# A change to a kernel

A Trainium2 kernel in Tile. Each change is traced through the code before it is run; then its result is given, and at the end why.

## The kernel

This version passes the check below. Parts that the changes do not touch are left out, as marked.

~~~python
import math
from contextlib import ExitStack
import concourse.bass as bass
import concourse.tile as tile
from concourse import mybir
from concourse._compat import with_exitstack
from concourse.masks import make_identity
F32 = mybir.dt.float32
BF16 = mybir.dt.bfloat16
I32 = mybir.dt.int32
U8 = mybir.dt.uint8
AF = mybir.ActivationFunctionType
OP = mybir.AluOpType
PSUM = bass.MemoryType.PSUM
P = 128
NEG0 = -1e9
NEG1 = -1e30
EPS_HEAD = 1e-6
EPS = 1e-5
LOW = 1e-30
HIGH = 1e20
@with_exitstack
def fast_path(
    ctx: ExitStack,
    tc: tile.TileContext,
    x: bass.AP,
    adj: bass.AP,
    w0: bass.AP,
    a_src: bass.AP,
    a_dst: bass.AP,
    bias0: bass.AP,
    lng0: bass.AP,
    lnb0: bass.AP,
    gamma1: bass.AP,
    beta1: bass.AP,
    gamma2: bass.AP,
    beta2: bass.AP,
    w1: bass.AP,
    b1: bass.AP,
    w2: bass.AP,
    b2: bass.AP,
    out: bass.AP,
    ok: bass.AP,
):
    nc = tc.nc
    B, N, D = x.shape
    H0, _, HO = w0.shape
    T = a_src.shape[2]
    DFF = w1.shape[1]
    H1 = 8
    HD = D // H1
    NB = N // P
    DC = D // P
    FC = DFF // P
# ... lines 55 to 102 stand in the diff
        return t
    bias0_r = rows(bias0, "bias0_r")
    lng0_r = rows(lng0, "lng0_r")
    lnb0_r = rows(lnb0, "lnb0_r")
    g1_r = rows(gamma1, "g1_r")
    be1_r = rows(beta1, "be1_r")
    g2_r = rows(gamma2, "g2_r")
    be2_r = rows(beta2, "be2_r")
    b2_r = rows(b2, "b2_r")
    w1_sb = const.tile([P, DC, DFF], F32, name="w1_sb")
    nc.scalar.dma_start(w1_sb, w1.rearrange("(c p) f -> p c f", p=P))
    w2_sb = const.tile([P, FC, D], F32, name="w2_sb")
# ... lines 115 to 131 stand in the diff
        t = two.tile([P, D], F32, name="na")
# ... lines 133 to 264 stand in the diff
            tiles = [ps_s.tile([P, 2, HALF], F32, name="ps") for _ in range(2)]
            for e in range(QUAD):
                q = e * HD
                nc.tensor.matmul(
                    tiles[e // 2][:, e % 2, :],
                    nT[q : q + HD, quad, keys],
                    nT[q : q + HD, quad, cols],
                    start=True,
                    stop=False,
                )
            for e in range(QUAD):
                nc.tensor.matmul(tiles[e // 2][:, e % 2, :], identb, negm[:, jb, cols], start=False, stop=True)
            ps = []
            for t in tiles:
                p = three.tile([P, 2, HALF], F32, name="p")
                nc.scalar.activation(p, t, AF.Exp, scale=SCALE1)
                ps.append(p)
            return ps
        def products(acc, ps, quad, jb):
            for pair in range(2):
                for e in range(2):
                    nc.tensor.matmul(
                        acc[pair][e * VW : (e + 1) * VW, :],
                        v1[:, jb, quad * QUAD + pair * 2 + e, :],
                        ps[pair][:, e, :],
                        start=jb == 0,
                        stop=jb == NB - 1,
                    )
        for n in range(NH):
            oT = one.tile([P, H1 // 2, HALF], F32, name="oT")
            for quad in range(H1 // QUAD):
                acc = [ps_o.tile([P, HALF], F32, name="po") for _ in range(2)]
                ps = scores(n, quad, 0)
                for jb in range(NB):
                    now = ps
                    if jb + 1 < NB:
                        ps = scores(n, quad, jb + 1)
                    products(acc, now, quad, jb)
                for pair in range(2):
                    nc.vector.tensor_copy(oT[:, quad * 2 + pair, :], acc[pair])
            for q in range(BPH):
                k = n * BPH + q
                pt = ps_t.tile([P, H1 // 2, P], F32, name="pt")
# ... lines 308 to 318 stand in the diff
        nc.vector.tensor_mul(o, av[:, :, 0:HD], rinv[:, :, None].to_broadcast([P, H1, HD]))
        of = o.rearrange("p h e -> p (h e)")
        nc.gpsimd.tensor_add(of, of, x1[:, k, :])
        nc.gpsimd.tensor_add(xs[:, k, :], x1[:, k, :], b2_r)
        nc.gpsimd.tensor_add(xs[:, k, :], xs[:, k, :], of)
        y = two.tile([P, 1, D], F32, name="y")
        norm_affine(y[:, 0, :], of, g2_r, be2_r)
        pt = ps_t.tile([P, BPH, P], F32, name="pt")
# ... lines 327 to 332 stand in the diff
            hid = one.tile([P, FC, HALF], F32, name="big")
            for f in range(FC):
                ph = ps_s.tile([P, HALF], F32, name="ps")
                for c in range(DC):
                    nc.tensor.matmul(
                        ph, w1_sb[:, c, f * P : (f + 1) * P], yT[:, c, cols], start=c == 0, stop=c == DC - 1
                    )
                nc.scalar.activation(hid[:, f, :], ph, AF.Gelu, bias=b1_sb[:, f : f + 1], scale=1.0)
            for q in range(BPH):
                k = n * BPH + q
                po = ps_o.tile([P, D], F32, name="po")
                for f in range(FC):
                    nc.tensor.matmul(
                        po, hid[:, f, q * P : (q + 1) * P], w2_sb[:, f, :], start=f == 0, stop=f == FC - 1
                    )
                z = two.tile([P, D], F32, name="z")
# ... lines 349 to 416 stand in the diff
    tc: tile.TileContext,
    x: bass.AP,
    adj: bass.AP,
    w0: bass.AP,
    a_src: bass.AP,
    a_dst: bass.AP,
    bias0: bass.AP,
    lng0: bass.AP,
    lnb0: bass.AP,
    gamma1: bass.AP,
    beta1: bass.AP,
    gamma2: bass.AP,
    beta2: bass.AP,
    w1: bass.AP,
    b1: bass.AP,
    w2: bass.AP,
    b2: bass.AP,
    out: bass.AP,
):
    nc = tc.nc
    B, N, D = x.shape
    H0, _, HO = w0.shape
    T = a_src.shape[2]
    DFF = w1.shape[1]
    H1 = 8
    HD = D // H1
    NB = N // P
    DC = D // P
    FC = DFF // P
    HALF = 512
    NH = N // HALF
    BPH = HALF // P
    R = H0 * T
    G = 32
    SCALE1 = 1.0 / math.sqrt(HD)
    assert H0 * HO == D and R <= G and DC * P == D and NB * P == N
    const = ctx.enter_context(tc.tile_pool(name="const", bufs=1))
    one = ctx.enter_context(tc.tile_pool(name="one", bufs=1))
    two = ctx.enter_context(tc.tile_pool(name="two", bufs=2))
    three = ctx.enter_context(tc.tile_pool(name="three", bufs=3))
    small = ctx.enter_context(tc.tile_pool(name="small", bufs=4))
    ps_s = ctx.enter_context(tc.tile_pool(name="ps_s", bufs=2, space=PSUM))
    ps_t = ctx.enter_context(tc.tile_pool(name="ps_t", bufs=2, space=PSUM))
    ps_o = ctx.enter_context(tc.tile_pool(name="ps_o", bufs=2, space=PSUM))
    ident = const.tile([P, P], F32, name="ident")
    make_identity(nc, ident)
    sel = const.tile([3 * G, R], BF16, name="sel")
    nc.vector.memset(sel, 0.0)
    for g in range(3):
        nc.vector.tensor_copy(sel[g * G : g * G + R, :], ident[g * G : g * G + R, g * G : g * G + R])
    mhalf = const.tile([P, H0], F32, name="mhalf")
    nc.vector.memset(mhalf, -0.5)
    w0_sb = const.tile([P, DC, H0, HO], F32, name="w0_sb")
    for c in range(DC):
        nc.scalar.dma_start(w0_sb[:, c], w0[:, c * P : (c + 1) * P, :].rearrange("h p e -> p h e"))
    w0f = w0_sb.rearrange("p c h e -> p c (h e)")
    avec = []
    for name, src in (("asrc", a_src), ("adst", a_dst)):
        a = const.tile([P, DC, 3 * G], F32, name=name)
        nc.vector.memset(a, 0.0)
        for h in range(H0):
            c, q = divmod(h * HO, P)
            nc.scalar.dma_start(a[q : q + HO, c, h * T : (h + 1) * T], src[h])
        for g in range(1, 3):
            nc.vector.tensor_copy(a[:, :, g * G : g * G + R], a[:, :, 0:R])
        avec.append(a)
    def rows(src, name):
        t = const.tile([P, D], F32, name=name)
        nc.scalar.dma_start(t, bass.AP(tensor=src.tensor, offset=src.offset, ap=[[0, P], [1, D]]))
        return t
    bias0_r = rows(bias0, "bias0_r")
    lng0_r = rows(lng0, "lng0_r")
    lnb0_r = rows(lnb0, "lnb0_r")
    g1_r = rows(gamma1, "g1_r")
    be1_r = rows(beta1, "be1_r")
    g2_r = rows(gamma2, "g2_r")
    be2_r = rows(beta2, "be2_r")
    b2_r = rows(b2, "b2_r")
    w1_sb = const.tile([P, DC, DFF], F32, name="w1_sb")
    nc.scalar.dma_start(w1_sb, w1.rearrange("(c p) f -> p c f", p=P))
    w2_sb = const.tile([P, FC, D], F32, name="w2_sb")
    nc.scalar.dma_start(w2_sb, w2.rearrange("(c p) d -> p c d", p=P))
    b1_sb = const.tile([P, FC], F32, name="b1_sb")
    nc.scalar.dma_start(b1_sb, b1.rearrange("c p -> p c"))
    def rstd(var, eps, n):
        v = small.tile([P, n], F32, name=f"v{n}")
        nc.vector.tensor_scalar(v, var, eps, None, op0=OP.add)
        r = small.tile([P, n], F32, name=f"r{n}")
        nc.gpsimd.tensor_tensor(r, v, mhalf[:, :n], op=OP.pow)
        return r
    def normalise(dst, src):
        st = small.tile([P, 6], F32, name="st")
        nc.vector.bn_stats(st, src)
        mv = small.tile([P, 2], F32, name="mv")
        nc.vector.bn_aggr(mv, st)
        r = rstd(mv[:, 1:2], EPS, 1)
        nc.vector.tensor_scalar(dst, src, mv[:, 0:1], r, op0=OP.subtract, op1=OP.mult)
    def norm_affine(dst, src, g, b):
        t = two.tile([P, D], F32, name="na")
        normalise(t, src)
        nc.gpsimd.tensor_mul(t, t, g)
        nc.gpsimd.tensor_add(dst, t, b)
    def transpose_rows(dst, src, k):
        pt = ps_t.tile([P, BPH, P], F32, name="pt")
        for c in range(DC):
            nc.tensor.transpose(pt[:, c, :], src[:, k, c * P : (c + 1) * P], ident)
        nc.scalar.copy(dst[:, :, k * P : (k + 1) * P], pt[:, :DC, :])
    def prepare(xb):
        xT = two.tile([P, DC, N], F32, name="fT")
        for k in range(NB):
            transpose_rows(xT, xb, k)
        h = one.tile([P, NB, D], F32, name="h")
        for k in range(NB):
            ph = ps_o.tile([P, D], F32, name="po")
            for c in range(DC):
                nc.tensor.matmul(ph, xT[:, c, k * P : (k + 1) * P], w0f[:, c, :], start=c == 0, stop=c == DC - 1)
            nc.vector.tensor_copy(h[:, k, :], ph)
        hT = one.tile([P, DC, N], F32, name="big")
        for m in range(DC):
            ph = ps_s.tile([P, N], F32, name="ps")
            for n in range(NH):
                cols = slice(n * HALF, (n + 1) * HALF)
                for c in range(DC):
                    nc.tensor.matmul(
                        ph[:, cols], w0f[:, c, m * P : (m + 1) * P], xT[:, c, cols], start=c == 0, stop=c == DC - 1
                    )
            nc.scalar.copy(hT[:, m, :], ph)
        parts = []
        for name, a in zip(("es3", "ed3"), avec):
            pe = ps_s.tile([P, N], F32, name="ps")
            for n in range(NH):
                cols = slice(n * HALF, (n + 1) * HALF)
                for c in range(DC):
                    nc.tensor.matmul(pe[: 3 * G, cols], a[:, c, :], hT[:, c, cols], start=c == 0, stop=c == DC - 1)
            e3 = two.tile([3 * G, N], BF16, name=name)
            rest = one.tile([3 * G, N], F32, name="rest")
            nc.scalar.copy(e3, pe[: 3 * G, :])
            for g in (1, 2):
                s = slice(g * G, (g + 1) * G)
                nc.vector.tensor_sub(rest[s], pe[s, :], e3[s])
                nc.vector.tensor_copy(e3[s], rest[s])
            s = slice(2 * G, 3 * G)
            nc.vector.tensor_sub(rest[s], rest[s], e3[s])
            nc.vector.tensor_copy(e3[s], rest[s])
            parts.append(e3)
        return h, parts[0], parts[1]
    def masks(b, k, neg1):
        ak = two.tile([P, N], I32, name="ak")
        nc.sync.dma_start(ak, adj[b, k * P : (k + 1) * P, :])
        mt = two.tile([P, T, N], U8, name="mt")
        for t in range(T):
            nc.gpsimd.tensor_scalar(mt[:, t, :], ak, float(t + 1), None, op0=OP.is_equal)
        neg0 = two.tile([P, N], F32, name="neg0")
        nc.gpsimd.tensor_scalar(neg0, ak, 0.0, NEG0, op0=OP.is_equal, op1=OP.mult)
        nc.gpsimd.tensor_scalar(neg1[:, k, :], ak, 0.0, NEG1, op0=OP.is_le, op1=OP.mult)
        return mt, neg0
    def logits0(k, hd, es3, ed3, mt, neg0, sums):
        w = two.tile([P, N], F32, name="w")
        for t in range(T):
            yield
            r = hd * T + t
            e = ps_s.tile([P, N], F32, name="ps")
            for n in range(NH):
                cols = slice(n * HALF, (n + 1) * HALF)
                nc.tensor.matmul(
                    e[:, cols], sel[:, r : r + 1].to_broadcast([3 * G, P]), ed3[:, cols], start=True, stop=False
                )
                nc.tensor.matmul(
                    e[:, cols],
                    es3[:, k * P : (k + 1) * P],
                    sel[:, r : r + 1].to_broadcast([3 * G, HALF]),
                    start=False,
                    stop=True,
                )
            if t == 0:
                nc.vector.tensor_mul(w, e, mt[:, t, :])
            else:
                nc.vector.copy_predicated(w, mt[:, t, :], e)
        p = three.tile([P, N], F32, name="p")
        nc.vector.scalar_tensor_tensor(p, w, 0.01, w, op0=OP.mult, op1=OP.max)
        mx = small.tile([P, 1], F32, name="mx")
        nc.vector.tensor_tensor_reduce(p, p, neg0, 1.0, -3e38, OP.add, OP.max, mx)
        nmx = small.tile([P, 1], F32, name="nmx")
        nc.vector.tensor_scalar(nmx, mx, -1.0, None, op0=OP.mult)
        nc.scalar.activation(p, p, AF.Exp, bias=nmx, scale=1.0, accum_out=sums[:, hd : hd + 1])
        return p
    def after0(k, av, sums, xb, h, x1, nrm):
        rinv = small.tile([P, H0], F32, name="rinv0")
        nc.vector.reciprocal(rinv, sums)
        o = two.tile([P, H0, HO], F32, name="o")
        nc.vector.tensor_mul(o, av, rinv[:, :, None].to_broadcast([P, H0, HO]))
        of = o.rearrange("p h e -> p (h e)")
        nc.gpsimd.tensor_add(of, of, bias0_r)
        nc.vector.scalar_tensor_tensor(of, of, 0.0, h[:, k, :], op0=OP.max, op1=OP.add)
        mv = small.tile([P, H0, 2], F32, name="mv0")
        for hd in range(H0):
            st = small.tile([P, 6], F32, name="st")
            nc.vector.bn_stats(st, o[:, hd, :])
            nc.vector.bn_aggr(mv[:, hd, :], st)
        r = rstd(mv[:, :, 1], EPS_HEAD, H0)
        nc.vector.tensor_sub(o, o, mv[:, :, 0:1].to_broadcast([P, H0, HO]))
        nc.vector.tensor_mul(o, o, r[:, :, None].to_broadcast([P, H0, HO]))
        nc.gpsimd.tensor_mul(of, of, lng0_r)
        nc.gpsimd.tensor_add(of, of, lnb0_r)
        nc.gpsimd.tensor_add(of, of, xb[:, k, :])
        normalise(x1[:, k, :], of)
        norm_affine(nrm[:, k, :], x1[:, k, :], g1_r, be1_r)
    def logits1(k, hd, nT, neg1, sums, mxs):
        c, q = divmod(hd * HD, P)
        s = ps_s.tile([P, N], F32, name="ps")
        for n in range(NH):
            cols = slice(n * HALF, (n + 1) * HALF)
# ... lines 629 to 632 left out
        mx = mxs[:, hd : hd + 1]
        nc.vector.tensor_tensor_reduce(p, s, neg1[:, k, :], SCALE1, -3e38, OP.add, OP.max, mx)
        nmx = small.tile([P, 1], F32, name="nmx")
        nc.vector.tensor_scalar(nmx, mx, -1.0, None, op0=OP.mult)
        nc.scalar.activation(p, p, AF.Exp, bias=nmx, scale=1.0, accum_out=sums[:, hd : hd + 1])
        return p
    def after1(k, av, sums, mxs, x1, xs, yT):
        edge = small.tile([P, H1], F32, name="edge")
        nc.vector.tensor_scalar(edge, mxs, NEG1 / 10, None, op0=OP.is_gt)
        rinv = small.tile([P, H1], F32, name="rinv1")
# ... lines 643 to 648 left out
        of = o.rearrange("p h e -> p (h e)")
# ... lines 650 to 654 left out
        pt = ps_t.tile([P, BPH, P], F32, name="pt")
# ... lines 656 to 661 left out
            hid = one.tile([P, FC, HALF], F32, name="big")
            for f in range(FC):
                ph = ps_s.tile([P, HALF], F32, name="ps")
# ... lines 665 to 671 left out
                po = ps_o.tile([P, D], F32, name="po")
# ... lines 673 to 680 left out
    def attention(nheads, width, front, values, after):
        todo = [(k, hd) for k in range(NB) for hd in range(nheads)]
        acc, weights, turned = {}, {}, {}
        def products(k, hd):
            if hd == 0:
                acc[k] = ps_o.tile([P, nheads, width], F32, name="po")
            pT = turned.pop((k, hd))
            for j in range(NB):
                nc.tensor.matmul(
                    acc[k][:, hd, :],
                    pT[:, j, :],
                    values[:, j, hd * width : (hd + 1) * width],
                    start=j == 0,
                    stop=j == NB - 1,
                )
                if j % BPH == BPH - 1:
                    yield
            if hd == nheads - 1:
                after(k, acc.pop(k))
        def turn(k, hd):
            p = weights.pop((k, hd))
            pT = turned[k, hd] = three.tile([P, NB, P], F32, name="pT")
            for g in range(NH):
                pt = ps_t.tile([P, BPH, P], F32, name="pt")
                for q in range(BPH):
                    j = g * BPH + q
                    nc.tensor.transpose(pt[:, q, :], p[:, j * P : (j + 1) * P], ident)
                nc.scalar.copy(pT[:, g * BPH : (g + 1) * BPH, :], pt)
                yield
        def logits(k, hd):
            weights[k, hd] = yield from front(k, hd)
        stages = (logits, turn, products)
        for i in range(len(todo) + len(stages) - 1):
            running = [f(*todo[i - s]) for s, f in enumerate(stages) if 0 <= i - s < len(todo)]
            while running:
                running = [r for r in running if next(r, running) is not running]
    with tc.For_i(0, B) as b:
        xb = two.tile([P, NB, D], F32, name="xb")
        nc.sync.dma_start(xb, x[b].rearrange("(k p) d -> p k d", p=P))
        h, es3, ed3 = prepare(xb)
        neg1 = one.tile([P, NB, N], BF16, name="neg1")
        x1 = one.tile([P, NB, D], F32, name="x1")
        nrm = one.tile([P, NB, D], F32, name="nrm")
        nT = two.tile([P, DC, N], F32, name="fT")
        sums, mxs, extra = {}, {}, {}
        def front0(k, hd):
            if hd == 0:
                extra[k] = masks(b, k, neg1)
                sums[k] = small.tile([P, H0], F32, name="sums0")
            return (yield from logits0(k, hd, es3, ed3, *extra[k], sums[k]))
        def done0(k, av):
            after0(k, av, sums.pop(k), xb, h, x1, nrm)
            transpose_rows(nT, nrm, k)
        attention(H0, HO, front0, h, done0)
        xs = one.tile([P, NB, D], F32, name="xs")
        yT = two.tile([P, DC, N], F32, name="fT")
# ... lines 737 to 747 left out
def tile_two_graph_layers(ctx: ExitStack, tc: tile.TileContext, *args: bass.AP):
    nc = tc.nc
    pool = ctx.enter_context(tc.tile_pool(name="outcome", bufs=1))
    ok = pool.tile([P, 1], F32, name="ok")
    fast_path(tc, *args, ok)
    verdict = pool.tile([1, 1], I32, name="verdict")
    with tc.tile_pool(name="ps_v", bufs=1, space=PSUM) as ps_v, tc.tile_pool(name="sb_v", bufs=1) as sb_v:
        ident = sb_v.tile([P, P], F32, name="ident_v")
# ... lines 756 to 758 left out
        least = sb_v.tile([1, 1], F32, name="least")
        nc.vector.tensor_reduce(least, row, axis=mybir.AxisListType.X, op=OP.min)
# ... lines 761 to 771 left out
def kernel(**inputs):
# ... lines 773 to 783 left out
    for name in _INS:
        a = _np.ascontiguousarray(laid[name])
        arrays[f"in_{name}_dram"] = a
        args.append(nc.dram_tensor(f"in_{name}_dram", a.shape, _mybir.dt.from_np(a.dtype), kind="ExternalInput").ap())
    shape = tuple(laid["x"].shape)
    args.append(nc.dram_tensor("out_0_dram", shape, F32, kind="ExternalOutput").ap())
# ... lines 790 to 793 left out
~~~

## The check

Each version is built for the chip and then run in the instruction-level simulator with its race detector on. The run must end, and the outputs must be finite and agree with the reference within bounds. A version can fail by a data race, a semaphore race, a deadlock, NaN or inf, wrong values, a read of memory that it has not written, or a refusal by the build. The simulator fills memory that was never written with NaN and refuses most reads of bytes that still belong to an earlier tile. Tile gives a tile its slot at its first write; tiles of one tag take their slots in the order in which the code first writes them, while other ready work may be reordered; a deadlock over slots is found when the kernel is built.

## Change 1, to the kernel above

~~~diff
--- before.py
+++ after.py
@@ -55,48 +55,54 @@
     HALF = 512
     NH = N // HALF
     BPH = HALF // P
-    R = H0 * T
-    G = 32
+    Q = 32
+    PAIR = 2
+    GB = 2
     VW = 64
     SCALE1 = 1.0 / math.sqrt(HD)
-    assert H0 * HO == D and R <= G and DC * P == D and NB * P == N
+    assert H0 * HO == D and PAIR * HO == P and H0 * Q == P and DC * P == D and NB * P == N
     const = ctx.enter_context(tc.tile_pool(name="const", bufs=1))
     one = ctx.enter_context(tc.tile_pool(name="one", bufs=1))
     two = ctx.enter_context(tc.tile_pool(name="two", bufs=2))
     three = ctx.enter_context(tc.tile_pool(name="three", bufs=3))
+    eight = ctx.enter_context(tc.tile_pool(name="eight", bufs=8))
     small = ctx.enter_context(tc.tile_pool(name="small", bufs=4))
     ps_s = ctx.enter_context(tc.tile_pool(name="ps_s", bufs=2, space=PSUM))
     ps_t = ctx.enter_context(tc.tile_pool(name="ps_t", bufs=2, space=PSUM))
     ps_o = ctx.enter_context(tc.tile_pool(name="ps_o", bufs=2, space=PSUM))
     ident = const.tile([P, P], F32, name="ident")
     make_identity(nc, ident)
-    sel = const.tile([3 * G, R], BF16, name="sel")
-    nc.vector.memset(sel, 0.0)
-    for g in range(3):
-        nc.vector.tensor_copy(sel[g * G : g * G + R, :], ident[g * G : g * G + R, g * G : g * G + R])
     identb = const.tile([P, P], BF16, name="identb")
     nc.vector.tensor_copy(identb, ident)
+    spread = const.tile([P, P], F32, name="spread")
+    nc.vector.memset(spread, 0.0)
+    for h in range(H0):
+        nc.vector.memset(spread[h * Q : h * Q + 1, :], 1.0)
     v1 = const.tile([P, NB, H1, VW], F32, name="v1")
     nc.vector.memset(v1, 0.0)
     nc.vector.memset(v1[:, :, :, HD : HD + 1], 1.0)
-    okr = const.tile([P, NB * H1], F32, name="okr")
+    mhalf = const.tile([P, GB * H0], F32, name="mhalf")
+    nc.vector.memset(mhalf, -0.5)
+    NR = NB * (H1 + 2 * H0)
+    okr = const.tile([P, NR], F32, name="okr")
     nc.vector.memset(okr, 1.0)
-    mhalf = const.tile([P, H0], F32, name="mhalf")
-    nc.vector.memset(mhalf, -0.5)
-    w0_sb = const.tile([P, DC, H0, HO], F32, name="w0_sb")
+    types = const.tile([P, B * NB], F32, name="types")
+    w0e = const.tile([P, DC, D + H0], F32, name="w0e")
     for c in range(DC):
-        nc.scalar.dma_start(w0_sb[:, c], w0[:, c * P : (c + 1) * P, :].rearrange("h p e -> p h e"))
-    w0f = w0_sb.rearrange("p c h e -> p c (h e)")
-    avec = []
-    for name, src in (("asrc", a_src), ("adst", a_dst)):
-        a = const.tile([P, DC, 3 * G], F32, name=name)
-        nc.vector.memset(a, 0.0)
         for h in range(H0):
-            c, q = divmod(h * HO, P)
-            nc.scalar.dma_start(a[q : q + HO, c, h * T : (h + 1) * T], src[h])
-        for g in range(1, 3):
-            nc.vector.tensor_copy(a[:, :, g * G : g * G + R], a[:, :, 0:R])
-        avec.append(a)
+            nc.scalar.dma_start(w0e[:, c, h * HO : (h + 1) * HO], w0[h, c * P : (c + 1) * P, :])
+    wsrc = const.tile([P, DC, P], F32, name="wsrc")
+    nc.vector.memset(wsrc, 0.0)
+    for src, dst in ((a_src, wsrc.rearrange("p c (h q) -> p c h q", q=Q)[:, :, :, 0]), (a_dst, w0e[:, :, D : D + H0])):
+        a = two.tile([P, H0, HO, T], F32, name="w")
+        nc.scalar.dma_start(
+            a.rearrange("p h e t -> p (h e t)"),
+            bass.AP(tensor=src.tensor, offset=src.offset, ap=[[0, P], [1, H0 * HO * T]]),
+        )
+        for c in range(DC):
+            t = two.tile([P, H0, HO], F32, name="nrm")
+            nc.vector.tensor_mul(t, w0e[:, c, 0:D].rearrange("p (h e) -> p h e", e=HO), a[:, :, :, 0])
+            nc.vector.tensor_reduce(dst[:, c, :], t, axis=mybir.AxisListType.X, op=OP.add)
     def rows(src, name):
         t = const.tile([P, D], F32, name=name)
         nc.scalar.dma_start(t, bass.AP(tensor=src.tensor, offset=src.offset, ap=[[0, P], [1, D]]))
@@ -115,17 +121,21 @@
     nc.scalar.dma_start(w2_sb, w2.rearrange("(c p) d -> p c d", p=P))
     b1_sb = const.tile([P, FC], F32, name="b1_sb")
     nc.scalar.dma_start(b1_sb, b1.rearrange("c p -> p c"))
+    def power(src, n, name):
+        r = small.tile([P, n], F32, name=name)
+        nc.gpsimd.tensor_tensor(r, src, mhalf[:, :n], op=OP.pow)
+        return r
     def rstd(var, eps, n):
         v = small.tile([P, n], F32, name=f"v{n}")
         nc.vector.tensor_scalar(v, var, eps, None, op0=OP.add)
-        r = small.tile([P, n], F32, name=f"r{n}")
-        nc.gpsimd.tensor_tensor(r, v, mhalf[:, :n], op=OP.pow)
-        return r
-    def normalise(dst, src):
+        return power(v, n, f"r{n}")
+    def statistics(src, mv):
         st = small.tile([P, 6], F32, name="st")
         nc.vector.bn_stats(st, src)
+        nc.vector.bn_aggr(mv, st)
+    def normalise(dst, src):
         mv = small.tile([P, 2], F32, name="mv")
-        nc.vector.bn_aggr(mv, st)
+        statistics(src, mv)
         r = rstd(mv[:, 1:2], EPS, 1)
         nc.vector.tensor_scalar(dst, src, mv[:, 0:1], r, op0=OP.subtract, op1=OP.mult)
     def norm_affine(dst, src, g, b):
@@ -133,132 +143,181 @@
         normalise(t, src)
         nc.gpsimd.tensor_mul(t, t, g)
         nc.gpsimd.tensor_add(dst, t, b)
-    def transpose_rows(dst, srcs, k):
-        pt = ps_t.tile([P, BPH, P], F32, name="pt")
-        for c in range(DC):
-            nc.tensor.transpose(pt[:, c, :], srcs[c], ident)
-        nc.scalar.copy(dst[:, :, k * P : (k + 1) * P], pt[:, :DC, :])
+    def transpose_rows(dst, src, k):
+        pt = ps_t.tile([P, DC, GB, P], F32, name="pt")
+        for g in range(GB):
+            for c in range(DC):
+                nc.tensor.transpose(pt[:, c, g, :], src[:, g, c * P : (c + 1) * P], ident)
+        nc.scalar.copy(dst[:, :, k * P : (k + GB) * P], pt.rearrange("p c g q -> p c (g q)"))
     xbs = {}
     def load_x(b):
         xbs[b] = one.tile([P, NB, D], F32, name="xb")
         nc.sync.dma_start(xbs[b], x[b].rearrange("(k p) d -> p k d", p=P))
-    def prepare(xb):
-        xT = two.tile([P, DC, N], F32, name="fT")
-        for k in range(NB):
-            transpose_rows(xT, [xb[:, k, c * P : (c + 1) * P] for c in range(DC)], k)
-        h = one.tile([P, NB, D], F32, name="h")
-        for k in range(NB):
-            ph = ps_o.tile([P, D], F32, name="po")
-            for c in range(DC):
-                nc.tensor.matmul(ph, xT[:, c, k * P : (k + 1) * P], w0f[:, c, :], start=c == 0, stop=c == DC - 1)
-            nc.vector.tensor_copy(h[:, k, :], ph)
-        hT = one.tile([P, DC, N], F32, name="big")
-        for m in range(DC):
-            ph = ps_s.tile([P, N], F32, name="ps")
-            for n in range(NH):
-                cols = slice(n * HALF, (n + 1) * HALF)
-                for c in range(DC):
-                    nc.tensor.matmul(
-                        ph[:, cols], w0f[:, c, m * P : (m + 1) * P], xT[:, c, cols], start=c == 0, stop=c == DC - 1
-                    )
-            nc.scalar.copy(hT[:, m, :], ph)
-        parts = []
-        for name, a in zip(("es3", "ed3"), avec):
-            pe = ps_s.tile([P, N], F32, name="ps")
-            for n in range(NH):
-                cols = slice(n * HALF, (n + 1) * HALF)
-                for c in range(DC):
-                    nc.tensor.matmul(pe[: 3 * G, cols], a[:, c, :], hT[:, c, cols], start=c == 0, stop=c == DC - 1)
-            e3 = one.tile([3 * G, N], BF16, name=name)
-            rest = two.tile([P, N], F32, name="w")[: 3 * G]
-            nc.scalar.copy(e3, pe[: 3 * G, :])
-            for g in (1, 2):
-                s = slice(g * G, (g + 1) * G)
-                nc.vector.tensor_sub(rest[s], pe[s, :], e3[s])
-                nc.vector.tensor_copy(e3[s], rest[s])
-            s = slice(2 * G, 3 * G)
-            nc.vector.tensor_sub(rest[s], rest[s], e3[s])
-            nc.vector.tensor_copy(e3[s], rest[s])
-            parts.append(e3)
-        return h, parts[0], parts[1]
     adj_blocks = {}
     def load_adj(i):
         b, k = divmod(i, NB)
         if b < B:
-            ak = adj_blocks[i] = two.tile([P, N], I32, name="ak")
-            nc.sync.dma_start(ak, adj[b, k * P : (k + 1) * P, :])
-    def masks(b, k, neg1):
-        ak = adj_blocks.pop(b * NB + k)
-        mt = two.tile([P, T, N], U8, name="mt")
-        for t in range(T):
-            nc.gpsimd.tensor_scalar(mt[:, t, :], ak, float(t + 1), None, op0=OP.is_equal)
-        neg0 = two.tile([P, N], F32, name="neg0")
-        nc.gpsimd.tensor_scalar(neg0, ak, 0.0, NEG0, op0=OP.is_equal, op1=OP.mult)
-        edge = two.tile([P, N], BF16, name="edge")
-        nc.gpsimd.tensor_scalar(edge, ak, 0.0, None, op0=OP.is_gt)
-        pt = ps_t.tile([P, NB, P], BF16, name="pt")
-        for j in range(NB):
-            nc.tensor.transpose(pt[:, j, :], edge[:, j * P : (j + 1) * P], identb)
-        nc.scalar.activation(neg1[:, :, k * P : (k + 1) * P], pt, AF.Copy, bias=NEG1, scale=-NEG1)
-        load_adj(b * NB + k + 2)
-        return mt, neg0
-    def logits0(k, hd, es3, ed3, mt, neg0, sums):
-        w = two.tile([P, N], F32, name="w")
-        for t in range(T):
-            yield
-            r = hd * T + t
-            e = ps_s.tile([P, N], F32, name="ps")
+            ak = adj_blocks[i] = three.tile([P, N], BF16, name="ak")
+            nc.gpsimd.dma_start(ak, adj[b, k * P : (k + 1) * P, :])
+    def prepare(xb, factors):
+        xT = one.tile([P, DC, N], F32, name="xT")
+        for k in range(0, NB, GB):
+            transpose_rows(xT, xb[:, k : k + GB, :], k)
+        es = ps_s.tile([P, NH, HALF], F32, name="ps")
+        for n in range(NH):
+            for c in range(DC):
+                nc.tensor.matmul(
+                    es[:, n, :], wsrc[:, c, :], xT[:, c, n * HALF : (n + 1) * HALF], start=c == 0, stop=c == DC - 1
+                )
+        esr = two.tile([P, NH, HALF], F32, name="w")
+        nc.scalar.copy(esr, es)
+        h = one.tile([P, NB, D + H0], F32, name="h")
+        for k in range(NB):
+            ph = ps_o.tile([P, D + H0], F32, name="po")
+            for c in range(DC):
+                nc.tensor.matmul(ph, xT[:, c, k * P : (k + 1) * P], w0e[:, c, :], start=c == 0, stop=c == DC - 1)
+            nc.vector.tensor_copy(h[:, k, :], ph)
+        cb = one.tile([P, H0, N], F32, name="cb")
+        for pair in range(H0 // PAIR):
+            pbs = [ps_s.tile([P, NH, HALF], F32, name="ps") for _ in range(PAIR)]
             for n in range(NH):
-                cols = slice(n * HALF, (n + 1) * HALF)
-                nc.tensor.matmul(
-                    e[:, cols], sel[:, r : r + 1].to_broadcast([3 * G, P]), ed3[:, cols], start=True, stop=False
+                for e in range(PAIR):
+                    q = slice((pair * PAIR + e) * Q, (pair * PAIR + e + 1) * Q)
+                    nc.tensor.matmul(pbs[e][:, n, :], spread[q, :], esr[q, n, :], start=True, stop=True)
+            for e in range(PAIR):
+                nc.scalar.activation(
+                    cb[:, pair * PAIR + e, :], pbs[e].rearrange("p n q -> p (n q)"), AF.Exp, scale=0.99
                 )
-                nc.tensor.matmul(
-                    e[:, cols],
-                    es3[:, k * P : (k + 1) * P],
-                    sel[:, r : r + 1].to_broadcast([3 * G, HALF]),
-                    start=False,
-                    stop=True,
-                )
-            if t == 0:
-                nc.vector.tensor_mul(w, e, mt[:, t, :])
-            else:
-                nc.vector.copy_predicated(w, mt[:, t, :], e)
-        p = three.tile([P, N], F32, name="p")
-        nc.vector.scalar_tensor_tensor(p, w, 0.01, w, op0=OP.mult, op1=OP.max)
-        mx = small.tile([P, 1], F32, name="mx")
-        nc.vector.tensor_tensor_reduce(p, p, neg0, 1.0, -3e38, OP.add, OP.max, mx)
-        nmx = small.tile([P, 1], F32, name="nmx")
-        nc.vector.tensor_scalar(nmx, mx, -1.0, None, op0=OP.mult)
-        nc.scalar.activation(p, p, AF.Exp, bias=nmx, scale=1.0, accum_out=sums[:, hd : hd + 1])
-        return p
-    def after0(k, av, sums, xb, h, x1):
-        rinv = small.tile([P, H0], F32, name="rinv0")
-        nc.vector.reciprocal(rinv, sums)
-        o = two.tile([P, H0, HO], F32, name="o")
-        nc.vector.tensor_mul(o, av, rinv[:, :, None].to_broadcast([P, H0, HO]))
-        of = o.rearrange("p h e -> p (h e)")
-        nc.gpsimd.tensor_add(of, of, bias0_r)
-        nc.vector.scalar_tensor_tensor(of, of, 0.0, h[:, k, :], op0=OP.max, op1=OP.add)
-        mv = small.tile([P, H0, 2], F32, name="mv0")
-        for hd in range(H0):
-            st = small.tile([P, 6], F32, name="st")
-            nc.vector.bn_stats(st, o[:, hd, :])
-            nc.vector.bn_aggr(mv[:, hd, :], st)
-        r = rstd(mv[:, :, 1], EPS_HEAD, H0)
-        nc.vector.tensor_sub(o, o, mv[:, :, 0:1].to_broadcast([P, H0, HO]))
-        nc.vector.tensor_mul(o, o, r[:, :, None].to_broadcast([P, H0, HO]))
-        nc.gpsimd.tensor_mul(of, of, lng0_r)
-        nc.gpsimd.tensor_add(of, of, lnb0_r)
-        nc.gpsimd.tensor_add(of, of, xb[:, k, :])
-        normalise(x1[:, k, :], of)
-        nrm = two.tile([P, D], F32, name="nrm")
-        norm_affine(nrm, x1[:, k, :], g1_r, be1_r)
-        nc.gpsimd.tensor_copy(v1[:, k, :, 0:HD], nrm.rearrange("p (h e) -> p h e", e=HD))
-        return nrm
-    def attention1(nT, negm, x1, xs, yT):
+        ed = h[:, :, D : D + H0]
+        nc.scalar.activation(factors, ed, AF.Exp)
+        dinv = one.tile([P, NB, H0], F32, name="dinv")
+        nc.scalar.activation(dinv, ed, AF.Exp, scale=-0.99)
+        v0 = one.tile([P, NB, H0, HO], F32, name="v0")
+        for k in range(NB):
+            nc.gpsimd.tensor_mul(
+                v0[:, k],
+                h[:, k, 0:D].rearrange("p (h e) -> p h e", e=HO),
+                factors[:, k, :, None].to_broadcast([P, H0, HO]),
+            )
+        for k in range(NB):
+            nc.gpsimd.tensor_add(xb[:, k, :], xb[:, k, :], lnb0_r)
+        return h, v0, cb, dinv
+    def masks(b):
+        mask = one.tile([P, NB, N], BF16, name="mask")
+        negm = one.tile([P, NB, N], BF16, name="negm")
+        for k in range(NB):
+            i = b * NB + k
+            ak = adj_blocks.pop(i)
+            pt = ps_t.tile([P, NB, P], BF16, name="pt")
+            for j in range(NB):
+                nc.tensor.transpose(pt[:, j, :], ak[:, j * P : (j + 1) * P], identb)
+            nc.vector.tensor_copy(mask[:, :, k * P : (k + 1) * P], pt)
+            nc.scalar.activation(negm[:, :, k * P : (k + 1) * P], pt, AF.Copy, bias=NEG1, scale=-NEG1)
+            nc.scalar.activation(ak, ak, AF.Square, bias=mhalf[:, 0:1], accum_out=types[:, i : i + 1])
+            load_adj(i + 3)
+        return mask, negm
+    def attention0(v0, cb, dinv, factors, mask, rinv, after):
+        for n in range(NH):
+            cols = slice(n * HALF, (n + 1) * HALF)
+            oT = two.tile([P, H0 // PAIR, HALF], F32, name="oT0")
+            for pair in range(H0 // PAIR):
+                acc = ps_s.tile([P, 2, HALF], F32, name="ps")
+                for j2 in range(0, NB, 2):
+                    ps = {}
+                    for jb in (j2, j2 + 1):
+                        for e in range(PAIR):
+                            hd = pair * PAIR + e
+                            p = ps[jb, e] = eight.tile([P, HALF], F32, name="p0")
+                            nc.vector.scalar_tensor_tensor(
+                                p, cb[:, hd, cols], dinv[:, jb, hd : hd + 1], mask[:, jb, cols], op0=OP.max, op1=OP.mult
+                            )
+                        for e in range(PAIR):
+                            for q in range(HO // Q):
+                                at = e * HO + q * Q
+                                nc.tensor.matmul(
+                                    acc[at : at + Q, 0, :],
+                                    v0[:, jb, pair * PAIR + e, q * Q : (q + 1) * Q],
+                                    ps[jb, e],
+                                    start=jb == 0,
+                                    stop=jb == NB - 1,
+                                )
+                    for e in range(PAIR):
+                        for jb in (j2, j2 + 1):
+                            at = e * HO + (jb - j2) * Q
+                            nc.tensor.matmul(
+                                acc[at : at + Q, 1, :],
+                                factors[:, jb, pair * PAIR + e : pair * PAIR + e + 1].to_broadcast([P, Q]),
+                                ps[jb, e],
+                                start=j2 == 0,
+                                stop=j2 == NB - 2,
+                            )
+                nc.scalar.copy(oT[:, pair, :], acc[:, 0, :])
+                sT = two.tile([P, HALF], F32, name="sT")
+                nc.vector.tensor_copy(sT, acc[:, 1, :])
+                pt = ps_t.tile([P, BPH, P], F32, name="pt")
+                for q in range(BPH):
+                    nc.tensor.transpose(pt[:, q, :], sT[:, q * P : (q + 1) * P], ident)
+                parts = pt.rearrange("p k (e i z) -> p k e i z", e=PAIR, z=Q)
+                sums = small.tile([P, BPH, PAIR], F32, name="sums")
+                nc.vector.tensor_copy(sums, parts[:, :, :, 0, 0])
+                nc.vector.tensor_add(sums, sums, parts[:, :, :, 1, 0])
+                nc.vector.reciprocal(rinv[:, n * BPH : (n + 1) * BPH, pair * PAIR : (pair + 1) * PAIR], sums)
+            for q in range(0, BPH, GB):
+                pt = ps_t.tile([P, GB, D], F32, name="pt")
+                for g in range(GB):
+                    for pair in range(H0 // PAIR):
+                        nc.tensor.transpose(
+                            pt[:, g, pair * P : (pair + 1) * P], oT[:, pair, (q + g) * P : (q + g + 1) * P], ident
+                        )
+                after(n * BPH + q, pt)
+    def after0(k, pt, rinv, xl, h, x1, nT):
+        blocks = slice(k, k + GB)
+        heads = [P, GB * H0, HO]
+        o = two.tile([P, GB, D], F32, name="o0")
+        oh = o.rearrange("p g (h e) -> p (g h) e", e=HO)
+        nc.vector.tensor_mul(
+            oh,
+            pt.rearrange("p g (h e) -> p (g h) e", e=HO),
+            rinv[:, blocks, :].rearrange("p g h -> p (g h)")[:, :, None].to_broadcast(heads),
+        )
+        nc.gpsimd.tensor_add(o, o, bias0_r[:, None, :].to_broadcast([P, GB, D]))
+        nc.vector.scalar_tensor_tensor(o, o, 0.0, h[:, blocks, 0:D], op0=OP.max, op1=OP.add)
+        s = small.tile([P, GB * H0], F32, name="s0")
+        nc.vector.tensor_reduce(s, oh, axis=mybir.AxisListType.X, op=OP.add)
+        nc.vector.scalar_tensor_tensor(
+            oh, s[:, :, None].to_broadcast(heads), -1.0 / HO, oh, op0=OP.mult, op1=OP.add
+        )
+        sq = two.tile([P, GB, D], F32, name="sq")
+        nc.scalar.activation(sq, o, AF.Square)
+        v = small.tile([P, GB * H0], F32, name="v0s")
+        nc.vector.tensor_reduce(v, sq.rearrange("p g (h e) -> p (g h) e", e=HO), axis=mybir.AxisListType.X, op=OP.add)
+        nc.vector.tensor_scalar(v, v, 1.0 / HO, EPS_HEAD, op0=OP.mult, op1=OP.add)
+        r = power(v, GB * H0, "r0")
+        nc.vector.tensor_mul(oh, oh, r[:, :, None].to_broadcast(heads))
+        nc.gpsimd.tensor_mul(o, o, lng0_r[:, None, :].to_broadcast([P, GB, D]))
+        nc.vector.tensor_add(o, o, xl[:, blocks, :])
+        mv = small.tile([P, GB, 2], F32, name="mv0")
+        for g in range(GB):
+            statistics(o[:, g, :], mv[:, g, :])
+        r = rstd(mv[:, :, 1], EPS, GB)
+        u = small.tile([P, GB], F32, name="u")
+        nc.vector.tensor_mul(u, r, r)
+        nc.vector.tensor_mul(u, u, mv[:, :, 1])
+        r1 = rstd(u, EPS, GB)
+        nrm = two.tile([P, GB, D], F32, name="nrm")
+        for g in range(GB):
+            nc.vector.tensor_scalar(
+                x1[:, k + g, :], o[:, g, :], mv[:, g, 0:1], r[:, g : g + 1], op0=OP.subtract, op1=OP.mult
+            )
+            nc.vector.scalar_tensor_tensor(
+                nrm[:, g, :], x1[:, k + g, :], r1[:, g : g + 1], g1_r, op0=OP.mult, op1=OP.mult
+            )
+        nc.gpsimd.tensor_add(nrm, nrm, be1_r[:, None, :].to_broadcast([P, GB, D]))
+        for g in range(GB):
+            nc.gpsimd.tensor_copy(v1[:, k + g, :, 0:HD], nrm[:, g, :].rearrange("p (h e) -> p h e", e=HD))
+        transpose_rows(nT, nrm, k)
+    def attention1(nT, negm, x1, xs, yT, rinv):
         QUAD = 4
-        rinv = one.tile([P, NB, H1], F32, name="rinv1")
         def scores(n, quad, jb):
             cols = slice(n * HALF, (n + 1) * HALF)
             keys = slice(jb * P, (jb + 1) * P)
@@ -308,11 +367,6 @@
                 for pair in range(H1 // 2):
                     nc.tensor.transpose(pt[:, pair, :], oT[:, pair, q * P : (q + 1) * P], ident)
                 after1(k, pt.rearrange("p a (e v) -> p (a e) v", v=VW), rinv[:, k, :], x1, xs, yT)
-        rf = rinv.rearrange("p k h -> p (k h)")
-        for op, bound in ((OP.max, LOW), (OP.min, HIGH)):
-            seen = small.tile([P, NB * H1], F32, name="seen")
-            nc.vector.scalar_tensor_tensor(seen, rf, bound, rf, op0=op, op1=OP.is_equal)
-            nc.vector.tensor_tensor(okr, okr, seen, op=OP.min)
     def after1(k, av, rinv, x1, xs, yT):
         nc.vector.reciprocal(rinv, av[:, :, HD])
         o = two.tile([P, H1, HD], F32, name="o")
@@ -327,6 +381,11 @@
         for c in range(DC):
             nc.tensor.transpose(pt[:, c, :], y[:, 0, c * P : (c + 1) * P], ident)
         nc.scalar.copy(yT[:, :, k * P : (k + 1) * P], pt[:, :DC, :])
+    def in_range(values):
+        for op, bound in ((OP.max, LOW), (OP.min, HIGH)):
+            seen = small.tile([P, NR], F32, name="seen")
+            nc.vector.scalar_tensor_tensor(seen, values, bound, values, op0=op, op1=OP.is_equal)
+            nc.vector.tensor_tensor(okr, okr, seen, op=OP.min)
     def mlp(b, yT, xs):
         for n in range(NH):
             cols = slice(n * HALF, (n + 1) * HALF)
@@ -349,68 +408,33 @@
                 nc.vector.tensor_add(z, po, xs[:, k, :])
                 normalise(z, z)
                 nc.sync.dma_start(out[b, k * P : (k + 1) * P, :], z)
-    def attention(nheads, width, front, values, after):
-        todo = [(k, hd) for k in range(NB) for hd in range(nheads)]
-        acc, weights, turned = {}, {}, {}
-        def products(k, hd):
-            if hd == 0:
-                acc[k] = ps_o.tile([P, nheads, width], F32, name="po")
-            pT = turned.pop((k, hd))
-            for j in range(NB):
-                nc.tensor.matmul(
-                    acc[k][:, hd, :],
-                    pT[:, j, :],
-                    values[:, j, hd * width : (hd + 1) * width],
-                    start=j == 0,
-                    stop=j == NB - 1,
-                )
-                if j % BPH == BPH - 1:
-                    yield
-            if hd == nheads - 1:
-                after(k, acc.pop(k))
-        def turn(k, hd):
-            p = weights.pop((k, hd))
-            pT = turned[k, hd] = two.tile([P, NB, P], F32, name="pT")
-            for g in range(NH):
-                pt = ps_t.tile([P, BPH, P], F32, name="pt")
-                for q in range(BPH):
-                    j = g * BPH + q
-                    nc.tensor.transpose(pt[:, q, :], p[:, j * P : (j + 1) * P], ident)
-                nc.scalar.copy(pT[:, g * BPH : (g + 1) * BPH, :], pt)
-                yield
-        def logits(k, hd):
-            weights[k, hd] = yield from front(k, hd)
-        stages = (logits, turn, products)
-        for i in range(len(todo) + len(stages) - 1):
-            running = [f(*todo[i - s]) for s, f in enumerate(stages) if 0 <= i - s < len(todo)]
-            while running:
-                running = [r for r in running if next(r, running) is not running]
     load_x(0)
-    load_adj(0)
-    load_adj(1)
+    for i in range(3):
+        load_adj(i)
     for b in range(B):
         xb = xbs.pop(b)
-        h, es3, ed3 = prepare(xb)
+        seen = two.tile([P, NR], F32, name="ranges")
+        rinv1 = seen[:, 0 : NB * H1].rearrange("p (k h) -> p k h", h=H1)
+        rinv0 = seen[:, NB * H1 : NB * (H1 + H0)].rearrange("p (k h) -> p k h", h=H0)
+        factors = seen[:, NB * (H1 + H0) : NR].rearrange("p (k h) -> p k h", h=H0)
+        h, v0, cb, dinv = prepare(xb, factors)
+        mask, negm = masks(b)
+        x1 = one.tile([P, NB, D], F32, name="x1")
+        nT = one.tile([P, DC, N], F32, name="nT")
+        attention0(v0, cb, dinv, factors, mask, rinv0, lambda k, pt: after0(k, pt, rinv0, xb, h, x1, nT))
         if b + 1 < B:
             load_x(b + 1)
-        neg1 = one.tile([P, NB, N], BF16, name="neg1")
-        x1 = one.tile([P, NB, D], F32, name="x1")
-        nT = two.tile([P, DC, N], F32, name="fT")
-        sums, extra = {}, {}
-        def front0(k, hd):
-            if hd == 0:
-                extra[k] = masks(b, k, neg1)
-                sums[k] = small.tile([P, H0], F32, name="sums0")
-            return (yield from logits0(k, hd, es3, ed3, *extra[k], sums[k]))
-        def done0(k, av):
-            nrm = after0(k, av, sums.pop(k), xb, h, x1)
-            transpose_rows(nT, [nrm[:, c * P : (c + 1) * P] for c in range(DC)], k)
-        attention(H0, HO, front0, h, done0)
         xs = one.tile([P, NB, D], F32, name="xs")
-        yT = two.tile([P, DC, N], F32, name="fT")
-        attention1(nT, neg1, x1, xs, yT)
+        yT = one.tile([P, DC, N], F32, name="yT")
+        attention1(nT, negm, x1, xs, yT, rinv1)
+        in_range(seen)
         mlp(b, yT, xs)
-    nc.vector.tensor_reduce(ok, okr, axis=mybir.AxisListType.X, op=OP.min)
+    right = const.tile([P, B * NB], F32, name="right")
+    nc.vector.tensor_scalar(right, types, N / 4, None, op0=OP.is_equal)
+    nc.vector.tensor_reduce(ok, right, axis=mybir.AxisListType.X, op=OP.min)
+    least = const.tile([P, 1], F32, name="least_r")
+    nc.vector.tensor_reduce(least, okr, axis=mybir.AxisListType.X, op=OP.min)
+    nc.vector.tensor_tensor(ok, ok, least, op=OP.min)
 @with_exitstack
 def general_path(
     ctx: ExitStack,
~~~

### Trace

1. Hunks in order.
   - Constants: `sel`, `w0_sb` and `avec` go. `spread`, `types`, `w0e`, `wsrc`, `Q`, `PAIR`, `GB`, a wider `okr` and `mhalf`, and pool `eight` (bufs=8) arrive. Tags `w` and `nrm` of `two` serve in setup.
   - `rstd` splits into `power` and `statistics`.
   - `transpose_rows` turns two blocks into one `pt`. `prepare` now makes `xT`, `h`, `cb`, `dinv`, `v0`, `factors`. `load_adj` casts by DMA. `masks` makes `mask`, `negm`, `types`. `attention0` and `after0` are new.
   - `rinv` becomes a view of `ranges`, checked by `in_range`.
   - Driver: the old `attention` goes; `xT`, `nT`, `yT` sit in `one`; `ok` joins `right` and `least_r`.

2. Sizes. `PAIR * HO == P` gives HO=64, `H0 * Q == P` gives H0=4, so D=256, DC=2, HD=32. `ps` is two banks by two slots, and `es` as `[P, NH, HALF]` fits for NH at most 2. Every `pt` is at most 2 KiB and `po` is 260*4=1040 bytes, so PSUM uses 4+2+2=8 banks. That closes.

3. Do the accumulation groups in `acc` clear each other? Bank 0: `at = e * HO + q * Q` gives quadrants 0,32,64,96, one group each, `start=jb == 0`. Bank 1: `at = e * HO + (jb - j2) * Q`. At j2=0, jb=0 opens quadrant 0 and jb=1 quadrant 32 for e=0, and 64 and 96 for e=1. At j2=2 and in the last trip each quadrant gets start False; stop falls at `j2 == NB - 2`. The Trainium skill's PSUM page puts the zero region at bank × quadrant, so each group keeps its bits. These are column tiles with disjoint partitions, which may share a bank. Closed.

4. Row tiles in `cb`: `spread[q, :]` has K=32, and e=0 and e=1 write `pbs[0]` and `pbs[1]`, which are different banks; the next n stays on the same pairing. `spread` is zeroed, with ones at rows 0,32,64,96. `wsrc` is zeroed before its columns h*32 are reduced, so `esr` rows in between are zero rather than unwritten. Closed.

5. Is the algebra right? exp(max(s+d, 0.01(s+d))) = exp(0.01s)·exp(d)·max(exp(0.99s), exp(-0.99d)). `cb` holds exp(0.99s) by query, `dinv` exp(-0.99d) by key, `factors` exp(d), and exp(0.01s) cancels in the quotient. `mask[:, jb, cols]` is key by query, as the transposes of `ak` make it. The sums are columns z=0 of i=0 and i=1, added with one PSUM input each. The values agree for edges 0 and 1.

6. Other edge types: only `a[:, :, :, 0]` is used. `types` sums (ak-0.5)², which equals N/4 exactly only when every entry is 0 or 1, so `ok` falls to 0 otherwise. The inputs are not printed; a type 2 would make `negm` +1e30. This stays open, without a finding.

7. `after0`: mean by `-1.0 / HO`, then variance, `lng0_r`, and `xl`, to which `prepare` already added `lnb0_r` after `transpose_rows` read the block. `u` = var·r² is the variance of the normalised row, with mean zero, so `r1` is the second norm. `mhalf` has 8 columns and `power(v, 8)` uses all of them. Gpsimd operands are all SBUF. `small` has four slots, and `r` and `r1` take two per call of tag `r2`. Closed.

8. Slots: `p0` takes 4 tiles per j2 out of 8. `ak` takes three: `load_adj(i + 3)` follows the last reader of block i, the in-place Square. Casting DMA is on gpsimd, the only queue the Trainium skill's DMA page allows for it. All of `ranges` is written before `in_range`: `factors` by `prepare`, `rinv0` by `attention0`, `rinv1` by `after1`. No cycle shows.

9. Space. What is N? The build accepts NH of 1 or 2, and `HALF = 512` with loops over NH points to N=1024. The passing fast path also economised against the general one: `xb`, `es3` and `ed3` moved to one buffer, `rest` was put in `w`, and `pT` went from three to two. At N=512 there would be no such pressure. Take N=1024, NB=8.

10. Does that N agree with the version that passes? With FC=8: const about 46 KiB (`v1` 16, rows 9, weights 18, small ones). `one`: xb 8, h 8, big 16, es3+ed3 4, neg1 16, x1 8, xs 8, oT 8 = 76. `two`: fT 8, w 4, ak 4, neg0 4, edge 2, pT 4, mt T, five 1 KiB tags, doubled = 62+2T. `three` 12, `small` about 3. The sum is about 199+2T KiB, under the roughly 208 KiB usable per partition that the Trainium skill's SBUF page gives. N=1024 is consistent.

11. The new version at N=1024, per partition.
   - `one`: xb 8, xT 8, h 8*260*4=8320 B (8.1), cb 4*1024*4=16, dinv 0.1, v0 8, mask 16, negm 16, x1 8, nT 8, xs 8, yT 8, oT 8 = about 120.2, plus `big` 2·FC.
   - `two`: w 4, nrm 2, na 1, sT 2, oT0 4, o0 2, sq 2, o 1, y 1, z 1, ranges 0.5 = 20.5, doubled 41.
   - `three`: ak 2, p 4, tripled 18. `eight`: p0 2 by 8 = 16.
   - const: v1 16, rows 9, ident, identb, spread 1.25, w0e 2, wsrc 1, okr 0.5, about 30, plus w1 and w2 at 2·FC.
   - Without any FC term and without `small`: 120+41+18+16+30 = 225 KiB, already over 208. With FC=8 it is about 257.

12. Can tags overlap? `one` and `two` stay open through the whole of `fast_path`, and the tags are distinct names, so each keeps its own slots. The removed tags gave back about 45 KiB (fT, neg0, edge, mt, pT, es3, ed3, ak), while cb, v0, mask, xT, nT, yT, p0, oT0, o0, sq and sT add about 100. The excess is 17 KiB or more even at the smallest DFF. At N=512 the sum would fit.

13. Forecast: the dataflow, PSUM groups and slot order hold. The one fault is space: the pools exceed a partition at N=1024, which the build meets before any run. The remaining doubt is N itself, since its value is not printed, and after it the edge types.

Verdict before the run: the build refuses it (chance of passing: 24 in 100).

### Result

The version was refused by the build.

~~~text
ValueError: Not enough space for pool "two" with 43 kb per partition, max_allocated=0 in MemoryType.SB. There was 25.65625 kb per partition left
  Pool allocated at kernel.py:66
  line 815, in kernel: tile_two_graph_layers(tc, *args)
~~~

## Trying a fix

Step 11 found this: 43 is pool `two` (counted there as 41; setup's `w` is T KiB, so T=5 likely), and 25.65625 is what `const` and `one` leave. With `three`, `eight` and `small` about 80.5 is wanted, so sharing slots of dead tiles must recover 55 KiB.

~~~diff
--- before.py
+++ after.py
@@ -178,5 +178,5 @@
                 nc.tensor.matmul(ph, xT[:, c, k * P : (k + 1) * P], w0e[:, c, :], start=c == 0, stop=c == DC - 1)
             nc.vector.tensor_copy(h[:, k, :], ph)
-        cb = one.tile([P, H0, N], F32, name="cb")
+        cb = one.tile([P, H0, N], F32, name="big")
         for pair in range(H0 // PAIR):
             pbs = [ps_s.tile([P, NH, HALF], F32, name="ps") for _ in range(PAIR)]
@@ -193,5 +193,5 @@
         dinv = one.tile([P, NB, H0], F32, name="dinv")
         nc.scalar.activation(dinv, ed, AF.Exp, scale=-0.99)
-        v0 = one.tile([P, NB, H0, HO], F32, name="v0")
+        v0 = one.tile([P, NB, H0, HO], F32, name="xs")
         for k in range(NB):
             nc.gpsimd.tensor_mul(
@@ -220,5 +220,5 @@
         for n in range(NH):
             cols = slice(n * HALF, (n + 1) * HALF)
-            oT = two.tile([P, H0 // PAIR, HALF], F32, name="oT0")
+            oT = two.tile([P, H0 // PAIR, HALF], F32, name="w")
             for pair in range(H0 // PAIR):
                 acc = ps_s.tile([P, 2, HALF], F32, name="ps")
@@ -351,5 +351,5 @@
                     )
         for n in range(NH):
-            oT = one.tile([P, H1 // 2, HALF], F32, name="oT")
+            oT = one.tile([P, H1 // 2, HALF], F32, name="mask")
             for quad in range(H1 // QUAD):
                 acc = [ps_o.tile([P, HALF], F32, name="po") for _ in range(2)]
@@ -421,10 +421,10 @@
         mask, negm = masks(b)
         x1 = one.tile([P, NB, D], F32, name="x1")
-        nT = one.tile([P, DC, N], F32, name="nT")
+        nT = one.tile([P, DC, N], F32, name="xT")
         attention0(v0, cb, dinv, factors, mask, rinv0, lambda k, pt: after0(k, pt, rinv0, xb, h, x1, nT))
         if b + 1 < B:
             load_x(b + 1)
         xs = one.tile([P, NB, D], F32, name="xs")
-        yT = one.tile([P, DC, N], F32, name="yT")
+        yT = one.tile([P, DC, N], F32, name="h")
         attention1(nT, negm, x1, xs, yT, rinv1)
         in_range(seen)
~~~

`one` gives back 16 for `cb` and 8 each for `v0`, `oT`, `nT` and `yT`, so 48 KiB; `two` falls to 35. Then 73.66 KiB stand against 35+18+16+3.5=72.5, a margin near 1.2. Each later tile is first written after its partner's last reader in the code, so no slot cycle should arise. The thin margin, and faults in the new dataflow that the refusal hid, are the remaining risks. Chance of passing: 77 in 100.

The patched version passed the check.

The pass confirms that the six shared tags fit the partition and that the dataflow, PSUM groups and slot order meet the check; it does not confirm the 1.2 KiB margin, T=5, or the FC=8 on which the 16 KiB for `cb` rests, and the patched version was not run on a chip. The patch cures the fault. It gives up overlap: `cb`, `h` and `v0` of the next graph now wait for `mlp`'s readers of `hid`, `yT` and `xs`. No single hunk was tested alone.

## Why change 1 failed

All pools open at once must fit in one partition; the message reports 25.65625 KiB left where `two` needs 43. Without `offset=`, every tag keeps its own slots until its pool closes, whether or not its tile is still read. Before the change, shared tags held the total down: `fT` served `xT`, `nT` and `yT`, and `big` served `hT` and `hid`. Change 1 gave `xT`, `nT` and `yT` a tag each in `one` and added `cb`, `v0` and `mask` there.

On a chip. The build refuses this version, so no program exists and nothing reaches a chip.

The trace in hindsight. The forecast was right, and for the real cause. Step 11 decided it, with step 10 fixing N=1024 by consistency, since N is not printed.

Some figures are off, and none of them changes the verdict. Steps 10 and 11 put the rows at 9 KiB, but `rows` is called eight times, for 8 KiB. Step 2 gives `po` 1040 bytes, but `attention1` takes 2 KiB under that tag, still one bank. Step 11 has `two` at 41 where the message says 43 kb: its 4 KiB for `w` leaves out the setup tile `a`, which is T KiB under the same tag. T is not printed; T=5 would give 43. Step 12's 45 KiB for the removed tags is low: the tags it names come to 48 without `mt`, and `mt` adds 2·T. Step 10's sum of 199+2T is under 208 only for T of 4 or less: at T=5 it gives 209, which the rows at 8 KiB bring down to about 208. Apart from the figures, step 1 says that `rstd` splits into `power` and `statistics`, but `statistics` is taken out of `normalise`.

The message settles the doubt on N: at N=512 `ranges` takes 0.25 KiB a slot, and no whole T brings `two` to 43. The patched version keeps `negm`, `types` and `right` and passed, which agrees with steps 3 to 5, 7 and 8. Lines 761 to 771, which follow the computation of `least`, are left out, so it is not shown that the outputs compared are those of `fast_path`. Whether its inputs hold an edge type above 1 stays open, since they are not printed.

To carry over. When a rewrite adds, enlarges or renames tiles or adds a pool, add slots times the bytes of the largest tile for every tag of every open pool, and ask of each new tag whether a dead tile's tag could have held it.
